# First raw-Bass version of the four-layer group-norm, gated-linear, hard-threshold residual block: hi/lo fp16 weights resident in SBUF, five hand-synchronised engine programs

A Trainium2 kernel in raw Bass, reviewed for correctness before it was run.

## The reference

~~~python
import numpy as np
import jax
import jax.numpy as jnp
def _softmax(x, axis=-1):
    return jax.nn.softmax(x, axis=axis)
def _gelu(x):
    return jax.nn.gelu(x, approximate=True)
def _silu(x):
    return jax.nn.silu(x)
def _sigmoid(x):
    return jax.nn.sigmoid(x)
def _layernorm(x, axis=-1, eps=1e-5):
    m = jnp.mean(x, axis=axis, keepdims=True)
    v = jnp.var(x, axis=axis, keepdims=True)
    return (x - m) / jnp.sqrt(v + eps)
def _scatter_add(tgt, idx, src, axis=0):
    return tgt.at[idx].add(src)
def _segment_sum(src, seg, n):
    return jax.ops.segment_sum(src, seg, n)
kernel_name = 'mk_conv_preact_d4_conv_nhwc1024_ceb4d6'
def setup_inputs(seed: int = 0):
    np.random.seed(seed)
    _w = jnp.asarray
    def _rec_inputs():
        import jax
        import jax.numpy as jnp
        _gk = jax.random.key(seed)
        x = 7.22e-05 + 1 * jax.random.normal(jax.random.fold_in(_gk, 1), (64, 16, 8, 1024), jnp.float32)
        return x
    x = _rec_inputs()
    def _L0_conv_setup():
        import jax, jax.numpy as jnp
        import numpy as np
        B, C, N, D = (64, 16, 8, 1024)
        key = jax.random.key(seed)
        k1, k2, k3 = jax.random.split(key, 3)
        coeffs = jax.random.normal(k1, (B, C, N, D), dtype=jnp.float32)
        bound = 1.0 / np.sqrt(D)
        W = jax.random.uniform(k2, (D, D), dtype=jnp.float32, minval=-bound, maxval=bound)
        b = jax.random.uniform(k3, (D,), dtype=jnp.float32, minval=-bound, maxval=bound)
        threshold = jnp.float32(0.1)
        return {'coeffs': coeffs, 'W': W, 'b': b, 'threshold': threshold}
    _L0_conv_all = _L0_conv_setup()
    _L0_conv_in = {k: v for k, v in _L0_conv_all.items() if k in ('W', 'b', 'threshold', )}
    del _L0_conv_all
    def _L1_conv_setup():
        import jax, jax.numpy as jnp
        import numpy as np
        B, C, N, D = (64, 16, 8, 1024)
        key = jax.random.key(seed)
        k1, k2, k3 = jax.random.split(key, 3)
        coeffs = jax.random.normal(k1, (B, C, N, D), dtype=jnp.float32)
        bound = 1.0 / np.sqrt(D)
        W = jax.random.uniform(k2, (D, D), dtype=jnp.float32, minval=-bound, maxval=bound)
        b = jax.random.uniform(k3, (D,), dtype=jnp.float32, minval=-bound, maxval=bound)
        threshold = jnp.float32(0.1)
        return {'coeffs': coeffs, 'W': W, 'b': b, 'threshold': threshold}
    _L1_conv_all = _L1_conv_setup()
    _L1_conv_in = {k: v for k, v in _L1_conv_all.items() if k in ('W', 'b', 'threshold', )}
    del _L1_conv_all
    def _L2_conv_setup():
        import jax, jax.numpy as jnp
        import numpy as np
        B, C, N, D = (64, 16, 8, 1024)
        key = jax.random.key(seed)
        k1, k2, k3 = jax.random.split(key, 3)
        coeffs = jax.random.normal(k1, (B, C, N, D), dtype=jnp.float32)
        bound = 1.0 / np.sqrt(D)
        W = jax.random.uniform(k2, (D, D), dtype=jnp.float32, minval=-bound, maxval=bound)
        b = jax.random.uniform(k3, (D,), dtype=jnp.float32, minval=-bound, maxval=bound)
        threshold = jnp.float32(0.1)
        return {'coeffs': coeffs, 'W': W, 'b': b, 'threshold': threshold}
    _L2_conv_all = _L2_conv_setup()
    _L2_conv_in = {k: v for k, v in _L2_conv_all.items() if k in ('W', 'b', 'threshold', )}
    del _L2_conv_all
    def _L3_conv_setup():
        import jax, jax.numpy as jnp
        import numpy as np
        B, C, N, D = (64, 16, 8, 1024)
        key = jax.random.key(seed)
        k1, k2, k3 = jax.random.split(key, 3)
        coeffs = jax.random.normal(k1, (B, C, N, D), dtype=jnp.float32)
        bound = 1.0 / np.sqrt(D)
        W = jax.random.uniform(k2, (D, D), dtype=jnp.float32, minval=-bound, maxval=bound)
        b = jax.random.uniform(k3, (D,), dtype=jnp.float32, minval=-bound, maxval=bound)
        threshold = jnp.float32(0.1)
        return {'coeffs': coeffs, 'W': W, 'b': b, 'threshold': threshold}
    _L3_conv_all = _L3_conv_setup()
    _L3_conv_in = {k: v for k, v in _L3_conv_all.items() if k in ('W', 'b', 'threshold', )}
    del _L3_conv_all
    return {
        "x": x,
        "L0_conv_W": _L0_conv_in["W"],
        "L0_conv_b": _L0_conv_in["b"],
        "L0_conv_threshold": _L0_conv_in["threshold"],
        "L1_conv_W": _L1_conv_in["W"],
        "L1_conv_b": _L1_conv_in["b"],
        "L1_conv_threshold": _L1_conv_in["threshold"],
        "L2_conv_W": _L2_conv_in["W"],
        "L2_conv_b": _L2_conv_in["b"],
        "L2_conv_threshold": _L2_conv_in["threshold"],
        "L3_conv_W": _L3_conv_in["W"],
        "L3_conv_b": _L3_conv_in["b"],
        "L3_conv_threshold": _L3_conv_in["threshold"],
    }
def reference(x, L0_conv_W, L0_conv_b, L0_conv_threshold, L1_conv_W, L1_conv_b, L1_conv_threshold, L2_conv_W, L2_conv_b, L2_conv_threshold, L3_conv_W, L3_conv_b, L3_conv_threshold):
    import jax
    import jax.numpy as jnp
    def _L0_conv_ref(coeffs, W, b, threshold):
        import jax, jax.numpy as jnp
        import numpy as np
        B, C, N, D = (64, 16, 8, 1024)
        gate = jax.nn.sigmoid(jnp.einsum('bcnd,ed->bcne', coeffs, W) + b)
        gated = coeffs * gate
        return jnp.where(jnp.abs(gated) < threshold, jnp.float32(0.0), gated)
    def _L1_conv_ref(coeffs, W, b, threshold):
        import jax, jax.numpy as jnp
        import numpy as np
        B, C, N, D = (64, 16, 8, 1024)
        gate = jax.nn.sigmoid(jnp.einsum('bcnd,ed->bcne', coeffs, W) + b)
        gated = coeffs * gate
        return jnp.where(jnp.abs(gated) < threshold, jnp.float32(0.0), gated)
    def _L2_conv_ref(coeffs, W, b, threshold):
        import jax, jax.numpy as jnp
        import numpy as np
        B, C, N, D = (64, 16, 8, 1024)
        gate = jax.nn.sigmoid(jnp.einsum('bcnd,ed->bcne', coeffs, W) + b)
        gated = coeffs * gate
        return jnp.where(jnp.abs(gated) < threshold, jnp.float32(0.0), gated)
    def _L3_conv_ref(coeffs, W, b, threshold):
        import jax, jax.numpy as jnp
        import numpy as np
        B, C, N, D = (64, 16, 8, 1024)
        gate = jax.nn.sigmoid(jnp.einsum('bcnd,ed->bcne', coeffs, W) + b)
        gated = coeffs * gate
        return jnp.where(jnp.abs(gated) < threshold, jnp.float32(0.0), gated)
    def _gn(v, G=32, eps=1e-5):
        B_, H_, W_, C_ = v.shape
        g = v.reshape(B_, H_, W_, G, C_ // G)
        m = jnp.mean(g, axis=(1, 2, 4), keepdims=True)
        s = jnp.var(g, axis=(1, 2, 4), keepdims=True)
        return ((g - m) / jnp.sqrt(s + eps)).reshape(v.shape)
    def _ln_c(v, eps=1e-6):
        m = jnp.mean(v, axis=-1, keepdims=True)
        s = jnp.var(v, axis=-1, keepdims=True)
        return (v - m) / jnp.sqrt(s + eps)
    def _ln_t(v, eps=1e-5):
        m = jnp.mean(v, axis=-1, keepdims=True)
        s = jnp.var(v, axis=-1, keepdims=True)
        return (v - m) / jnp.sqrt(s + eps)
    def _to_tokens(v):
        B_, H_, W_, C_ = v.shape
        return v.reshape(B_, H_ * W_, C_)
    def _from_tokens(t, like):
        return t.reshape(like.shape)
    x = x + _L0_conv_ref(_gn(x), L0_conv_W, L0_conv_b, L0_conv_threshold)
    x = x + _L1_conv_ref(_gn(x), L1_conv_W, L1_conv_b, L1_conv_threshold)
    x = x + _L2_conv_ref(_gn(x), L2_conv_W, L2_conv_b, L2_conv_threshold)
    x = x + _L3_conv_ref(_gn(x), L3_conv_W, L3_conv_b, L3_conv_threshold)
    return x
_drawn_inputs = setup_inputs
def setup_inputs(seed=0):
    import zlib
    import numpy as np
    out = dict(_drawn_inputs(seed))
    spreads = {}
    factors = {'L0_conv_b': 8.0, 'L1_conv_b': 26.46, 'L2_conv_b': 33.386, 'L3_conv_b': 40.787}
    for name, (base, spread) in spreads.items():
        noise = np.random.default_rng([zlib.crc32(name.encode()), seed]).standard_normal(out[name].shape)
        drawn = base * np.exp(spread * noise) if base else spread * noise
        out[name] = jnp.asarray(drawn.astype(out[name].dtype))
    for name, factor in factors.items():
        out[name] = (out[name] * factor).astype(out[name].dtype)
    return out
~~~

## The kernel

A first version; none has passed the check yet.

The kernel holds channels on partitions and processes four samples per block, keeping all four layers' weights in SBUF as scaled high and low fp16 halves so that three fp16 matmuls stand in for one fp32 product. Group statistics come from `bn_stats` on pairwise interleaved samples; 32x32 Vector transposes gather them per group and spread the coefficients back. ScalarE does the sigmoid, magnitude and normalisation, VectorE the gating and threshold, GpSimd the coefficients and residual add, and SyncE the loads and stores. Each layer's epilogue is interleaved with the next layer's normalisation, and the first and last blocks are peeled from the runtime loop (on TensorE only the first).

~~~python
from contextlib import ExitStack
import concourse.bass as bass
from concourse import mybir
P = 128
F32 = mybir.dt.float32
F16 = mybir.dt.float16
U32 = mybir.dt.uint32
ALU = mybir.AluOpType
ACT = mybir.ActivationFunctionType
LAYERS = 4
SAMPLES = 4
N_IN_SAMPLE = 128
ROWS = SAMPLES * N_IN_SAMPLE
EPS = 1e-5
X_SCALE = 256.0
W_SUM_LIMIT = 16384.0
W_SUM_FLOOR = 1e-30
GROUP = 3
TURN = 32
def build(nc, x_dram, w_dram, b_dram, thr_dram, out_dram):
    blocks, chunks = x_dram.shape[0], x_dram.shape[1]
    tiles = chunks
    steps_per_block = LAYERS * tiles
    piece = chunks * P
    with ExitStack() as ctx:
        def sb(name, shape, dt):
            return ctx.enter_context(nc.sbuf_tensor(name, shape, dt))
        def sem(name):
            return ctx.enter_context(nc.semaphore(name))
        w_hi = sb("w_hi", [P, LAYERS, tiles, piece], F16)
        w_lo = sb("w_lo", [P, LAYERS, tiles, piece], F16)
        resid = sb("resid", [P, chunks, ROWS], F32)
        normed = sb("normed", [P, chunks, ROWS], F32)
        n_hi = sb("n_hi", [P, 2, chunks, ROWS], F16)
        n_lo = sb("n_lo", [P, 2, chunks, ROWS], F16)
        gated = sb("gated", [P, 2, ROWS], F32)
        stage = sb("stage", [P, 4, ROWS], F32)
        stats = sb("stats", [P, 3, TURN], F32)
        stats_turned = sb("stats_turned", [P, 3, TURN], F32)
        group_stats = sb("group_stats", [P, 2, 2], F32)
        coef_turned = sb("coef_turned", [P, 2, 2], F32)
        coef = sb("coef", [P, 2, 2, TURN], F32)
        minus_half = sb("minus_half", [P, 1], F32)
        bias = sb("bias", [P, LAYERS, tiles], F32)
        threshold = sb("threshold", [P, LAYERS], F32)
        w_sum = sb("w_sum", [P, LAYERS, tiles], F32)
        w_max = sb("w_max", [P, LAYERS, tiles], F32)
        w_inv = sb("w_inv", [P, LAYERS, tiles], F32)
        w_scale = sb("w_scale", [P, LAYERS, tiles], F32)
        w_unscale = sb("w_unscale", [P, LAYERS, tiles], F32)
        z_scale = sb("z_scale", [P, LAYERS, tiles], F32)
        banks = ctx.enter_context(nc.psum_tensor("banks", [P, tiles, ROWS], F32))
        products = sem("products")
        gates = sem("gates")
        gated_ready = sem("gated_ready")
        magnitudes = sem("magnitudes")
        kept = sem("kept")
        summed = sem("summed")
        stats_ready = sem("stats_ready")
        turned = sem("turned")
        aggregated = sem("aggregated")
        inv_std = sem("inv_std")
        coef_ready = sem("coef_ready")
        spread = sem("spread")
        normed_ready = sem("normed_ready")
        hi_ready = sem("hi_ready")
        lo_ready = sem("lo_ready")
        var_eps = sem("var_eps")
        x_loaded = [sem(f"x_loaded{k}") for k in range(chunks)]
        stored = [sem(f"stored{j}") for j in range(4)]
        w_loaded = [sem(f"w_loaded{j}") for j in range(2)]
        w_summed = sem("w_summed")
        w_max_ready = sem("w_max_ready")
        w_limited = sem("w_limited")
        w_inverted = sem("w_inverted")
        w_scaled = sem("w_scaled")
        w_hi_ready = sem("w_hi_ready")
        w_ready = sem("w_ready")
        w_unscaled = sem("w_unscaled")
        z_scales = sem("z_scales")
        constants = sem("constants")
        params = sem("params")
        def stage_piece(q):
            return stage[:, 2 * (q % 2):2 * (q % 2) + 2, :].rearrange("p a n -> p (a n)")
        def of_sample(ap, s):
            return ap.rearrange("p (h r q) -> p h r q", h=2, q=2)[:, s // 2, :, s % 2]
        def first_tile(blk, layer):
            return blk * steps_per_block + layer * tiles
        block = ctx.enter_context(nc.Block())
        @block.sync
        def _(sp):
            def load_x(blk, k):
                sp.dma_start(resid[:, k, :], x_dram[blk, k]).then_inc(x_loaded[k], 16)
            def load_w(q):
                if q >= 2:
                    sp.wait_ge(w_ready, q - 1)
                sp.dma_start(stage_piece(q), w_dram[q // tiles, q % tiles]).then_inc(w_loaded[q % 2], 16)
            def turn_over(blk, more):
                for k in range(chunks):
                    sp.wait_ge(summed, first_tile(blk, LAYERS - 1) + k + 1)
                    if more:
                        load_x(blk + 1, k)
                    sp.dma_start(out_dram[blk, k], stage[:, k % 4, :]).then_inc(stored[k % 4], 16)
            load_w(0)
            load_w(1)
            load_x(0, 0)
            load_x(0, 1)
            sp.dma_start(bias[:], b_dram).then_inc(params, 16)
            sp.dma_start(threshold[:], thr_dram).then_inc(params, 16)
            for k in range(2, chunks):
                load_x(0, k)
            for q in range(2, LAYERS * tiles):
                load_w(q)
            turn_over(0, True)
            with sp.Fori(1, blocks - 1) as blk:
                turn_over(blk, True)
            turn_over(blocks - 1, False)
            for j in range(4):
                sp.wait_ge(stored[j], 16 * blocks * chunks // 4)
        @block.tensor
        def _(pe):
            def wait_w(layer, e, first):
                if first:
                    pe.wait_ge(w_ready, layer * tiles + e + 1)
            def add_chunk(layer, e, k):
                for w, n in ((w_hi, n_hi), (w_hi, n_lo), (w_lo, n_hi)):
                    last = nc.tensor.matmul(
                        banks[:, e, :], w[:, layer, e, k * P:(k + 1) * P], n[:, layer % 2, k, :],
                        start=(k == 0 and w is w_hi and n is n_hi), stop=(k == chunks - 1 and w is w_lo))
                if k == chunks - 1:
                    last.then_inc(products, 1)
            def layer_products(blk, layer, first):
                base = first_tile(blk, layer)
                for k in range(chunks):
                    pe.wait_ge(lo_ready, base + k + 1)
                    for e in range(GROUP):
                        if k == 0:
                            wait_w(layer, e, first)
                            if not (first and layer == 0):
                                pe.wait_ge(kept, base - tiles + e + 1)
                        add_chunk(layer, e, k)
                for e in range(GROUP, tiles):
                    wait_w(layer, e, first)
                    if not (first and layer == 0):
                        pe.wait_ge(kept, base - tiles + e + 1)
                    for k in range(chunks):
                        add_chunk(layer, e, k)
            for layer in range(LAYERS):
                layer_products(0, layer, True)
            with pe.Fori(1, blocks) as blk:
                for layer in range(LAYERS):
                    layer_products(blk, layer, False)
        @block.scalar
        def _(act):
            def sum_piece(q):
                layer, e = divmod(q, tiles)
                act.wait_ge(w_loaded[q % 2], 16 * (q // 2 + 1))
                nc.scalar.activation(w_hi[:, layer, e, :], stage_piece(q), ACT.Abs,
                                     accum_out=w_sum[:, layer, e:e + 1]).then_inc(w_summed, 1)
            def split_piece(q):
                layer, e = divmod(q, tiles)
                act.wait_ge(w_scaled, q + 1)
                nc.scalar.activation(w_hi[:, layer, e, :], stage_piece(q), ACT.Copy,
                                     scale=w_scale[:, layer, e:e + 1]).then_inc(w_hi_ready, 1)
            def gate(blk, layer, e):
                t = first_tile(blk, layer) + e
                act.wait_ge(products, t + 1)
                nc.scalar.activation(banks[:, e, :], banks[:, e, :], ACT.Sigmoid,
                                     bias=bias[:, layer, e:e + 1],
                                     scale=z_scale[:, layer, e:e + 1]).then_inc(gates, 1)
            def magnitude(blk, layer, e):
                t = first_tile(blk, layer) + e
                act.wait_ge(gated_ready, t + 1)
                nc.scalar.activation(banks[:, e, :], gated[:, e % 2, :], ACT.Abs).then_inc(magnitudes, 1)
            def normalise(n, k):
                act.wait_ge(spread, n + 1)
                for s in range(SAMPLES):
                    last = nc.scalar.activation(
                        of_sample(normed[:, k, :], s), of_sample(resid[:, k, :], s), ACT.Identity,
                        scale=coef[:, k % 2, 0, s:s + 1], bias=coef[:, k % 2, 1, s:s + 1])
                last.then_inc(normed_ready, 1)
            def high_part(n, k, half):
                act.wait_ge(normed_ready, n + 1)
                nc.scalar.activation(n_hi[:, half, k, :], normed[:, k, :], ACT.Copy,
                                     scale=X_SCALE).then_inc(hi_ready, 1)
            def finish(blk, layer, first=False, more=True):
                last_layer = layer == LAYERS - 1
                to_norm = first_tile(blk, layer) + tiles
                if first:
                    act.wait_ge(z_scales, layer + 1)
                for s in range(tiles + 2):
                    if s < tiles:
                        gate(blk, layer, s)
                    if s >= 2 and more:
                        normalise(to_norm + s - 2, s - 2)
                    if s < tiles:
                        magnitude(blk, layer, s)
                    if s >= 2 and more:
                        high_part(to_norm + s - 2, s - 2, (layer + 1) % 2)
                    if first and not last_layer:
                        if s < tiles:
                            sum_piece((layer + 1) * tiles + s)
                        if 1 <= s <= tiles:
                            split_piece((layer + 1) * tiles + s - 1)
            act.wait_ge(params, 32)
            for k in range(chunks):
                sum_piece(k)
                normalise(k, k)
                high_part(k, k, 0)
                split_piece(k)
            for layer in range(LAYERS):
                finish(0, layer, first=True)
            with act.Fori(1, blocks - 1) as blk:
                for layer in range(LAYERS):
                    finish(blk, layer)
            for layer in range(LAYERS):
                finish(blocks - 1, layer, more=layer < LAYERS - 1)
        @block.vector
        def _(dve):
            def gating(blk, layer, e):
                t = first_tile(blk, layer) + e
                dve.wait_ge(gates, t + 1)
                nc.vector.tensor_tensor(gated[:, e % 2, :], normed[:, e, :], banks[:, e, :],
                                        ALU.mult).then_inc(gated_ready, 1)
            def keep(blk, layer, e):
                t = first_tile(blk, layer) + e
                dve.wait_ge(magnitudes, t + 1)
                nc.vector.scalar_tensor_tensor(
                    out=gated[:, e % 2, :], in0=banks[:, e, :], scalar=threshold[:, layer:layer + 1],
                    in1=gated[:, e % 2, :], op0=ALU.is_ge, op1=ALU.mult).then_inc(kept, 1)
            def statistics(n, k):
                for h in range(2):
                    half = resid[:, k, h * 2 * N_IN_SAMPLE:(h + 1) * 2 * N_IN_SAMPLE]
                    last = nc.vector.bn_stats(
                        stats[:, :, 2 * h:2 * h + 2].rearrange("p v s -> p s v"), half)
                last.then_inc(stats_ready, 1)
                dve.wait_ge(stats_ready, n + 1)
                nc.vector.transpose(stats_turned[:].rearrange("p v c -> p (v c)"),
                                    stats[:].rearrange("p v c -> p (v c)")).then_inc(turned, 1)
                dve.wait_ge(turned, n + 1)
                nc.vector.bn_aggr(group_stats[:, k % 2, :],
                                  stats_turned[:].rearrange("p v c -> p c v")).then_inc(aggregated, 1)
            def spread_coef(n, k):
                dve.wait_ge(coef_ready, n + 1)
                nc.vector.transpose(coef[:, k % 2, :, :],
                                    coef_turned[:, k % 2, :].unsqueeze(2).to_broadcast([P, 2, TURN]))\
                    .then_inc(spread, 1)
            def low_part(n, k, half):
                dve.wait_ge(hi_ready, n + 1)
                nc.vector.scalar_tensor_tensor(
                    out=n_lo[:, half, k, :], in0=normed[:, k, :], scalar=X_SCALE,
                    in1=n_hi[:, half, k, :], op0=ALU.mult, op1=ALU.subtract).then_inc(lo_ready, 1)
            def scale_piece(q):
                layer, e = divmod(q, tiles)
                col = slice(e, e + 1)
                dve.wait_ge(w_limited, q + 1)
                nc.vector.reciprocal(w_inv[:, layer, col], w_max[:, layer, col]).then_inc(w_inverted, 1)
                dve.wait_ge(w_inverted, q + 1)
                nc.vector.tensor_scalar(w_scale[:, layer, col].bitcast(U32), w_inv[:, layer, col].bitcast(U32),
                                        0x7F800000, None, ALU.bitwise_and).then_inc(w_scaled, 1)
            def low_piece(q):
                layer, e = divmod(q, tiles)
                dve.wait_ge(w_hi_ready, q + 1)
                nc.vector.scalar_tensor_tensor(
                    out=w_lo[:, layer, e, :], in0=stage_piece(q), scalar=w_scale[:, layer, e:e + 1],
                    in1=w_hi[:, layer, e, :], op0=ALU.mult, op1=ALU.subtract).then_inc(w_ready, 1)
            def layer_scales(layer):
                nc.vector.reciprocal(w_unscale[:, layer, :], w_scale[:, layer, :]).then_inc(w_unscaled, 1)
                dve.wait_ge(w_unscaled, layer + 1)
                nc.vector.tensor_scalar(z_scale[:, layer, :], w_unscale[:, layer, :], 1.0 / X_SCALE, None,
                                        ALU.mult).then_inc(z_scales, 1)
            def finish(blk, layer, first=False, more=True):
                last_layer = layer == LAYERS - 1
                to_norm = first_tile(blk, layer) + tiles
                for s in range(tiles + 2):
                    if s >= 2 and more:
                        spread_coef(to_norm + s - 2, s - 2)
                    if s < tiles:
                        gating(blk, layer, s)
                    if 1 <= s <= tiles and more:
                        if last_layer:
                            dve.wait_ge(x_loaded[s - 1], 16 * (blk + 2))
                        else:
                            dve.wait_ge(summed, first_tile(blk, layer) + s)
                        statistics(to_norm + s - 1, s - 1)
                    if s < tiles:
                        keep(blk, layer, s)
                    if s >= 2 and more:
                        low_part(to_norm + s - 2, s - 2, (layer + 1) % 2)
                    if first and not last_layer:
                        if s < tiles:
                            scale_piece((layer + 1) * tiles + s)
                        if 1 <= s <= tiles:
                            low_piece((layer + 1) * tiles + s - 1)
                        if s == tiles:
                            layer_scales(layer + 1)
            nc.vector.memset(minus_half[:], -0.5).then_inc(constants, 1)
            nc.vector.memset(stats[:], 1.0).then_inc(constants, 1)
            dve.wait_ge(constants, 2)
            dve.wait_ge(params, 32)
            for k in range(chunks + 1):
                if k < chunks:
                    dve.wait_ge(x_loaded[k], 16)
                    statistics(k, k)
                    scale_piece(k)
                    spread_coef(k, k)
                    low_part(k, k, 0)
                    low_piece(k)
            layer_scales(0)
            for layer in range(LAYERS):
                finish(0, layer, first=True)
            with dve.Fori(1, blocks - 1) as blk:
                for layer in range(LAYERS):
                    finish(blk, layer)
            for layer in range(LAYERS):
                finish(blocks - 1, layer, more=layer < LAYERS - 1)
        @block.gpsimd
        def _(pool):
            def coefficients(n, k):
                ring = k % 2
                mean, var = group_stats[:, ring, 0:1], group_stats[:, ring, 1:2]
                std_inv, shift = coef_turned[:, ring, 0:1], coef_turned[:, ring, 1:2]
                pool.wait_ge(aggregated, n + 1)
                nc.gpsimd.tensor_scalar(var, var, EPS, None, ALU.add).then_inc(var_eps, 1)
                pool.wait_ge(var_eps, n + 1)
                nc.gpsimd.tensor_tensor(std_inv, var, minus_half[:], ALU.pow).then_inc(inv_std, 1)
                pool.wait_ge(inv_std, n + 1)
                nc.gpsimd.tensor_scalar(shift, mean, std_inv, -1.0, ALU.mult, ALU.mult).then_inc(coef_ready, 1)
            def add(blk, layer, e, first):
                t = first_tile(blk, layer) + e
                pool.wait_ge(kept, t + 1)
                if layer < LAYERS - 1:
                    out = resid[:, e, :]
                else:
                    out = stage[:, e % 4, :]
                    if not first:
                        pool.wait_ge(stored[e % 4], 32 * blk + 16 * (e // 4))
                    elif e >= 4:
                        pool.wait_ge(stored[e % 4], 16)
                nc.gpsimd.tensor_tensor(out, resid[:, e, :], gated[:, e % 2, :], ALU.add).then_inc(summed, 1)
            def limit_piece(q):
                layer, e = divmod(q, tiles)
                col = slice(e, e + 1)
                pool.wait_ge(w_summed, q + 1)
                nc.gpsimd.partition_all_reduce(w_max[:, layer, col], w_sum[:, layer, col], P,
                                               bass.bass_isa.ReduceOp.max).then_inc(w_max_ready, 1)
                pool.wait_ge(w_max_ready, q + 1)
                nc.gpsimd.tensor_scalar(w_max[:, layer, col], w_max[:, layer, col], 1.0 / W_SUM_LIMIT,
                                        W_SUM_FLOOR, ALU.mult, ALU.max).then_inc(w_limited, 1)
            def finish(blk, layer, first=False, more=True):
                to_norm = first_tile(blk, layer) + tiles
                for s in range(tiles + 1):
                    if s >= 1 and more:
                        if s < tiles:
                            coefficients(to_norm + s - 1, s - 1)
                    if s < tiles:
                        add(blk, layer, s, first)
                    if s == tiles and more:
                        coefficients(to_norm + s - 1, s - 1)
                    if first and layer < LAYERS - 1 and s < tiles:
                        limit_piece((layer + 1) * tiles + s)
            pool.wait_ge(constants, 2)
            for k in range(chunks):
                limit_piece(k)
                coefficients(k, k)
            for layer in range(LAYERS):
                finish(0, layer, first=True)
            with pool.Fori(1, blocks - 1) as blk:
                for layer in range(LAYERS):
                    finish(blk, layer)
            for layer in range(LAYERS):
                finish(blocks - 1, layer, more=layer < LAYERS - 1)
def kernel(**inputs):
    import numpy as np
    import concourse.bacc as bacc
    from concourse.bass_utils import run_bass_kernel_spmd
    x = np.asarray(inputs["x"])
    d = x.shape[-1]
    chunks, blocks = d // P, x.shape[0] // SAMPLES
    xt = x.reshape(blocks, 2, 2, N_IN_SAMPLE, chunks, P).transpose(0, 4, 5, 1, 3, 2)
    w = [np.asarray(inputs[f"L{i}_conv_W"]).reshape(chunks, P, chunks, P).transpose(0, 3, 2, 1)
         for i in range(LAYERS)]
    b = [np.asarray(inputs[f"L{i}_conv_b"]).reshape(chunks, P).T for i in range(LAYERS)]
    thr = [np.broadcast_to(np.asarray(inputs[f"L{i}_conv_threshold"]).reshape(1, 1), (P, 1))
           for i in range(LAYERS)]
    arrays = {
        "x_t": np.ascontiguousarray(xt).reshape(blocks, chunks, P, ROWS),
        "w_t": np.ascontiguousarray(np.stack(w)).reshape(LAYERS, chunks, P, chunks * P),
        "b_t": np.ascontiguousarray(np.stack(b, axis=1)),
        "thr_t": np.ascontiguousarray(np.concatenate(thr, axis=1)),
    }
    nc = bacc.Bacc("TRN2", target_bir_lowering=False, num_devices=1)
    args = [nc.dram_tensor(name, a.shape, mybir.dt.from_np(a.dtype), kind="ExternalInput").ap()
            for name, a in arrays.items()]
    out = nc.dram_tensor("out_t", (blocks, chunks, P, ROWS), F32, kind="ExternalOutput").ap()
    build(nc, *args, out)
    r = run_bass_kernel_spmd(nc, [arrays], core_ids=[0])
    got = r.results[0]["out_t"].reshape(blocks, chunks, P, 2, N_IN_SAMPLE, 2)
    return np.ascontiguousarray(got.transpose(0, 3, 5, 4, 1, 2)).reshape(x.shape)
~~~

## The check

The check is the build for the chip, then a run in the instruction-level simulator with its race detector on. The run must end, and the outputs must be finite and agree with the reference within bounds. The ways it can end:

A. it passes
B. a data race: two accesses to the same memory (SBUF, PSUM or DRAM) that nothing orders, a PSUM bank conflict among them
C. a semaphore race: a wait that different increments can meet, or an increment or clear that is not ordered with a wait and can change what the wait sees
D. deadlock or hang: instructions wait on each other for ever, whether the build finds the cycle, the simulator stops, or the run times out
E. NaN or inf turns up in an output or on the way
F. wrong values: finite, but they differ from the reference by more than the check allows
G. a read of memory that was never written or still holds another tile's data, or an access out of bounds
H. the build refuses the kernel: no space, an operand or instruction that the hardware rules do not allow, or a check of the builder such as low-precision accumulation
I. the chip stops the program with an error

## The review, before the run

Sizes: `blocks` is 16, `chunks` and `tiles` are 8, `ROWS` is 512.

**Space.** The large SBUF tensors take 204 KiB per partition and the small ones about 2.2 KiB. The Trainium skill's SBUF page gives about 208 KiB usable, so this is tight but fits. PSUM is exactly eight banks.

**Layout.** Rows are `(h, n, q)`, so the even/odd split of `bn_stats` separates samples. Each 32-partition transpose block is one group of 32 channels. Unused `stats` columns are preset to 1.0, so filler partitions stay finite. `w_t` gives `[d_in, e_in]` stationary slices. These are right.

**Weights and stage.** `load_w(q)` waits for `w_ready >= q-1`, so piece q-2 is finished before its half of `stage` is reloaded. Output use of `stage` starts at layer 3, after `low_piece(31)` in VectorE order. The `stored` targets, `32*blk + 16*(e//4)`, match two stores per slot per block, and the final 512 is reached.

**DMA semaphores.** Each `x_loaded[k]`, `stored[j]` and `w_loaded[j]` has one transfer in flight. `params` is awaited at its full total of 32.

**PSUM.** PE rewrites bank e only after `kept` of the previous layer. Sigmoid, gating, Abs and keep alternate through `gates`, `gated_ready` and `magnitudes`. One start and one stop are set per bank group.

**n_hi/n_lo.** The half for layer L+1 is written after a gate of layer L, hence after all of PE's layer L-1 work.

**Statistics rings.** `group_stats`, `coef_turned` and `coef` are closed by `coef_ready`, `aggregated` and `hi_ready`.

**Deadlock.** Step s of each engine needs only step s-1, or earlier work of step s, on the others. This holds for the first-block weight preparation and for the last-layer `x_loaded` wait.

**Numerics.** Weights scale by about 512 to 1024 and activations by 256, both inside fp16. Only low-times-low is dropped.

**Builder.** The three-dimensional broadcast input of `nc.vector.transpose`, the strided `[P, 2, 3]` output of `bn_stats`, and `ALU.pow` on GpSimd are the forms that might be refused.

**gated, the least trusted place.** It has two slots. `gating(e)` overwrites `gated[:, e % 2, :]`, which GpSimd's `add(e-2)` reads. `gating` itself waits only for `dve.wait_ge(gates, t + 1)`, so the release of the slot must come from elsewhere.

In layers 0 to 2, step s-1 runs `dve.wait_ge(summed, first_tile(blk, layer) + s)`. That makes adds 0..s-2 complete before `gating(s)`. In the last layer of blocks 0 to 14, the wait on `x_loaded[s - 1]` does the same, because SP issues that load only after `summed`. `spread_coef` adds a further chain through `coef_ready`.

The final call is `finish(blocks - 1, layer, more=layer < LAYERS - 1)`. With layer 3 of block 15, `more` is False. The condition `1 <= s <= tiles and more` removes the `summed`/`x_loaded` wait, and `s >= 2 and more` removes `spread_coef`.

VectorE then waits only for `gates` and `magnitudes`. `gates` comes from ScalarE, which waits for `products`. PE waits for `lo_ready` and the previous layer's `kept`. None of these passes through GpSimd's adds of this layer.

Concretely, t = 504 for e = 0. `add(0)` waits `kept >= 505` and then reads `gated[:, 0, :]`. `gating(2)` waits `gates >= 507` and writes the same bytes. No path orders the read before the write, and the same holds for e = 3 to 7. GpSimd may also sit in its `stored` wait before reading.

PE spacing may leave the numbers correct in practice, but a detector based on ordering should report it. A wait in `gating` for `summed >= t - 1` when e >= 2 would close it.

Chances: A 7%, B 71%, C 3%, D 3%, E 1%, F 3%, G 2%, H 9%, I 1%.

Forecast: B

## The result

The version failed with a data race.

~~~text
RaceCondition: Single-core race (core 0)
WRITE(gated) without proper synchronization with prior op READ(gated) which is Pool instruction #2173, but this WRITE is only synchronized with Pool instructions through #2172.
Prior Instruction I-6069 :  PL TensorTensor wait:S[stored0]>=480 out=[dt.float32@stage_set:[[2048, 128], [1, 512]]] in=[dt.float32@resid_set:[[4096, 128], [1, 512]], dt.float32@gated_set:[[1024, 128], [1, 512]]] op=AluOpType.add  update:S[summed]++1
Current Instruction I-5060 : DVE TensorTensor wait:S[gates]>=507 out=[dt.float32@gated_set:[[1024, 128], [1, 512]]] in=[dt.float32@normed_set+1024:[[4096, 128], [1, 512]], dt.float32@banks_set+1024:[[4096, 128], [1, 512]]] op=AluOpType.mult  update:S[gated_ready]++1
~~~

## The repair

A later version passed the same check. Against the failing version:

~~~diff
--- before.py
+++ after.py
@@ -41,6 +41,7 @@
         coef_turned = sb("coef_turned", [P, 2, 2], F32)
         coef = sb("coef", [P, 2, 2, TURN], F32)
         minus_half = sb("minus_half", [P, 1], F32)
+        eps = sb("eps", [P, 1], F32)
         bias = sb("bias", [P, LAYERS, tiles], F32)
         threshold = sb("threshold", [P, LAYERS], F32)
         w_sum = sb("w_sum", [P, LAYERS, tiles], F32)
@@ -237,6 +238,7 @@
                 dve.wait_ge(stats_ready, n + 1)
                 nc.vector.transpose(stats_turned[:].rearrange("p v c -> p (v c)"),
                                     stats[:].rearrange("p v c -> p (v c)")).then_inc(turned, 1)
+                dve.wait_ge(constants, 3)
                 dve.wait_ge(turned, n + 1)
                 nc.vector.bn_aggr(group_stats[:, k % 2, :],
                                   stats_turned[:].rearrange("p v c -> p c v")).then_inc(aggregated, 1)
@@ -275,6 +277,8 @@
                 for s in range(tiles + 2):
                     if s >= 2 and more:
                         spread_coef(to_norm + s - 2, s - 2)
+                    if 2 <= s < tiles and not more:
+                        dve.wait_ge(summed, first_tile(blk, layer) + s - 1)
                     if s < tiles:
                         gating(blk, layer, s)
                     if 1 <= s <= tiles and more:
@@ -295,8 +299,9 @@
                         if s == tiles:
                             layer_scales(layer + 1)
             nc.vector.memset(minus_half[:], -0.5).then_inc(constants, 1)
+            nc.vector.memset(eps[:], EPS).then_inc(constants, 1)
             nc.vector.memset(stats[:], 1.0).then_inc(constants, 1)
-            dve.wait_ge(constants, 2)
+            dve.wait_ge(constants, 3)
             dve.wait_ge(params, 32)
             for k in range(chunks + 1):
                 if k < chunks:
@@ -321,9 +326,10 @@
                 mean, var = group_stats[:, ring, 0:1], group_stats[:, ring, 1:2]
                 std_inv, shift = coef_turned[:, ring, 0:1], coef_turned[:, ring, 1:2]
                 pool.wait_ge(aggregated, n + 1)
-                nc.gpsimd.tensor_scalar(var, var, EPS, None, ALU.add).then_inc(var_eps, 1)
+                nc.gpsimd.tensor_tensor(var, var, eps[:], ALU.add).then_inc(var_eps, 1)
                 pool.wait_ge(var_eps, n + 1)
                 nc.gpsimd.tensor_tensor(std_inv, var, minus_half[:], ALU.pow).then_inc(inv_std, 1)
+                pool.wait_ge(constants, 3)
                 pool.wait_ge(inv_std, n + 1)
                 nc.gpsimd.tensor_scalar(shift, mean, std_inv, -1.0, ALU.mult, ALU.mult).then_inc(coef_ready, 1)
             def add(blk, layer, e, first):
@@ -359,7 +365,7 @@
                         coefficients(to_norm + s - 1, s - 1)
                     if first and layer < LAYERS - 1 and s < tiles:
                         limit_piece((layer + 1) * tiles + s)
-            pool.wait_ge(constants, 2)
+            pool.wait_ge(constants, 3)
             for k in range(chunks):
                 limit_piece(k)
                 coefficients(k, k)
~~~

## Which parts matter

Each of these was run through the same check:

- only the part of the repair at lines 44 to 44 (from `bias = sb("bias", [P, LAYERS, tiles], F32)`) of the failing version: failed with a data race, as before
- only the part of the repair at lines 240 to 240 (from `dve.wait_ge(turned, n + 1)`) of the failing version: deadlocked ("DeadlockException: Deadlock detected! / simulate(): machine quiescent with 30 timeline(s) still parked — deadlock: /   core 0 I-2066: parked on SemWait { wait: SyncWait { sync_type: semaphore, id: 111, ant_name: Some("spread"), wait_mode: sem_ge_imm, wait_value: Some(1), wait_reg: None }, receive_overhead_ns: 8 }")
- only the part of the repair at lines 278 to 278 (from `if s < tiles:`) of the failing version: passed the check
- only the part of the repair at lines 362 to 362 (from `pool.wait_ge(constants, 2)`) of the failing version: deadlocked ("DeadlockException: Deadlock detected! / simulate(): machine quiescent with 29 timeline(s) still parked — deadlock: /   core 0 I-2066: parked on SemWait { wait: SyncWait { sync_type: semaphore, id: 111, ant_name: Some("spread"), wait_mode: sem_ge_imm, wait_value: Some(1), wait_reg: None }, receive_overhead_ns: 8 }")

## Why

`gated` has two slots, chosen by `e % 2`. `gating(e)` on VectorE overwrites the slot that GpSimd's `add(e-2)` reads, so it needs proof that this add has finished. `gating` itself only has `dve.wait_ge(gates, t + 1)`.

In most of the kernel the proof comes as a side effect of preparing the next normalisation. At loop step s, after `gating(s)`, VectorE runs `dve.wait_ge(summed, first_tile(blk, layer) + s)`. That covers adds 0 to s-1, and `gating(s+1)` overwrites the slot of `add(s-1)`. In the last layer `x_loaded[s - 1]` stands in, since SP issues that load after its own `summed` wait. `spread_coef`, through `coef_ready`, gives a second path.

All of these depend on `more`. The final call, `finish(blocks - 1, layer, more=layer < LAYERS - 1)`, sets it False for layer 3 of block 15. Both `1 <= s <= tiles and more` and `s >= 2 and more` then fail. VectorE is left with `gates` and `magnitudes`, and neither chain passes through this layer's adds.

The message names exactly this place:
- The layer's first tile is 15·32 + 3·8 = 504.
- The Pool read waits `S[stored0]>=480`, which is `32 * blk` for block 15 with e = 0. Its `gated_set` and `resid_set` operands carry no offset. It is `add` for t = 504.
- The write waits `S[gates]>=507` and reads `banks_set+1024`, which is 2·512. It is `gating` for e = 2, t = 506.

Both touch slot 0. VectorE is "only synchronized with Pool instructions through #2172", one short of the add. This fits the code: the last Pool signal VectorE took is `coef_ready` from layer 2's closing `coefficients(to_norm + s - 1, s - 1)`, and `add(0)` follows it in Pool order.

The repair's working lines are `if 2 <= s < tiles and not more:` and `dve.wait_ge(summed, first_tile(blk, layer) + s - 1)`. At s = 2 the wait is for 505, reached when the add for t = 504 completes. At s = 7 it is 510, reached when the add for e = 5 completes. The increment sits on the add itself, so the read really precedes the write. This is a cure, not a silencing. It adds no cycle: `add(s-2)` needs `keep(s-2)`, which stands earlier in VectorE's program. This part alone passed the check.

The rest has nothing to do with the race. It moves EPS from an immediate into a memset tile and raises the count on `constants` from two to three. The `eps` allocation alone left the race as before.

Two of the new or raised waits, tried alone, deadlocked, because the failing version increments `constants` only twice:
- With the wait at line 240, VectorE issues its two memsets, enters `statistics(0, 0)` and stops before the first `bn_aggr`. Its own `spread_coef(0, 0)` stands later in that program.
- With the wait at line 362, Pool stops before its first `limit_piece`, so `coefficients(0, 0)` never runs and `coef_ready` never rises.

In both cases ScalarE's `normalise(0, 0)` waits for `spread` to reach 1, the parked wait that is printed. The missing third increment comes from the repair's `eps` memset.

The remaining `eps` lines were not run alone. They are not needed, since the `summed` wait passed without them. The evidence does not settle whether the simulated outputs were actually wrong in the failing version.

## On a chip

The hazard is real on a chip: the Trainium skill's architecture overview says the engines run in parallel and that unsynchronised access to the same memory is a real hazard. If `add(e-2)` ran late, it would add part of tile e's product to the residual, giving silently wrong values in the last block's output. Nothing shown says how often that timing would occur; VectorE's work on the tile between gives the add some time but no guarantee.

## The review in hindsight

The review was right in letter, buffer and place. The deciding step was to note that "the release of the slot must come from elsewhere", list every wait that supplied it, and then re-check that list in the one call where `more` is False. It named t = 504 for the read and `gates >= 507` for the write before the run; the second appears in the message, and the first follows from the message's `S[stored0]>=480`.

Its proposed fix, `summed >= t - 1` for e >= 2, gives 505 at t = 506, the same value as the repair's wait. In `finish` with `more` true that wait would be redundant but harmless (not run).

One passage uses s in two senses: it says that "step s-1 runs" the wait written with `+ s`, and then credits it with adds 0..s-2. At step s-1 the code's value is `first_tile + s - 1`, which does cover those adds, so the conclusion stands.

The operand forms it listed as possible builder refusals were accepted: the run with only the `summed` wait passed with them unchanged.

## What to carry to other kernels

When a ring slot is released only as a side effect of a wait placed there for other work, check each peeled or flagged call in which that work is skipped. For every slot, name the wait that orders each reader of the old data before the next writer, and follow it through the final trip as well as the steady loop. When a wait's target is raised, count the increments that exist: here a wait for 3 with only two increments deadlocked.
